# A change to a kernel

A Trainium2 kernel in raw Bass for eight cores. Each change is traced through the code before it is run; then its result is given, and at the end why.

## The inputs

From the reference program:

~~~python
kernel_name = 'mk_decoder_preln_d1_seqx_r2_6950f6'
~~~

The reference program's inputs, by name, type and shape, before any split over the cores:

~~~text
x: float32 [16, 100, 512]
ctx_1024: float32 [16, 722, 512]
L0_attn_qkv_w: float32 [1536, 512]
L0_attn_qkv_b: float32 [1536]
L0_attn_out_w: float32 [512, 512]
L0_attn_out_b: float32 [512]
L0_attn_decay_alpha: float32 [16]
L0_xattn_W_qkv: float32 [512, 1536]
L0_xattn_W_proj: float32 [512, 512]
L0_xattn_b_proj: float32 [512]
L0_ffn_router_w: float32 [16, 512]
L0_ffn_router_b: float32 [16]
L0_ffn_expert_w: float32 [16, 512, 512]
~~~

## The kernel

This version passes the check below. Parts that the changes do not touch are left out, as marked.

~~~python
from contextlib import ExitStack
import concourse.bass as bass
from concourse import mybir
F32 = mybir.dt.float32
F16 = mybir.dt.float16
ALU = mybir.AluOpType
ACT = mybir.ActivationFunctionType
AX = mybir.AxisListType
P = 128
NCORES = 8
B, T, D = 16, 100, 512
LB = B // NCORES
NTK = LB * T
S = 722
H, HD = 16, 32
E = 16
KD = D // P
HB = P // HD
NC = -(-S // P)
CS = [min(P, S - c * P) for c in range(NC)]
SH = S // 2
VW = 2 * HD + 1
NU = LB * KD
NSTEP = NU * NC
SROWS = 3 * HD
PADQ = P - T
WS = 64.0
SCALE = float(HD) ** -0.5
LN_EPS = 1e-5
EPS = 1e-10
BIG = 3.0e38
PR = 4
PV_LAG = PR - 1
NRAW = 4
ESLOTS = 7
BANKS = 8
WARM_UP = 20
IDLE_PRODUCTS = 3
PIECES = [("qkv", 0, KD), ("qkv", 1, KD), ("qkv", 2, KD), ("ctx0", 0, KD // 2), ("ctx0", 1, KD // 2), ("xqkv", 1, KD),
          ("xqkv", 2, KD), ("wo", 0, KD), ("xqkv", 0, KD), ("ctx1", 0, KD // 2), ("ctx1", 1, KD // 2), ("wp", 0, KD)]
PIECES += [("expert", e, KD) for e in range(E)]
CHUNKS = [(i, kd) for i, (_, _, n) in enumerate(PIECES) for kd in range(n)]
PIECE = {(name, k): i for i, (name, k, _) in enumerate(PIECES)}
def chunks_to(piece):
    return sum(n for _, _, n in PIECES[:piece + 1])
def chunks_of(piece):
    return range(chunks_to(piece) - PIECES[piece][2], chunks_to(piece))
NH = 7
STEPS = [(u, c) for u in range(NU) for c in range(NC)]
STD_AT, NORM_AT, TURN_AT, ROUTE_AT = (5, 2), (5, 3), (5, 4), (6, 0)
def after(step, n):
    return STEPS[STEPS.index(step) + n]
IDLE_AT = ((5, 1), (5, 2), (5, 3))
POINTS = [f"M{j}" for j in range(HB + 1)] + STEPS
DEALT = [
    ("M0", 2, [("K", 4, 0), ("K", 4, 1)]),
    ("M4", 1, [("K", 5, 0)]),
    ((0, 0), 2, [("K", 5, 1), ("V", 1, 0), ("K", 6, 0), ("K", 6, 1), ("K", 7, 0), ("K", 7, 1)]),
    ((2, 0), 3, [("V", 1, 1), ("V", 1, 2), ("V", 1, 3), ("V", 1, 4), ("V", 1, 5)]), ((4, 3), KD, [("X", 0)]),
    (TURN_AT, 1, [("T", 0)]), (ROUTE_AT, 1, [("R", 0)]), ((6, 1), 2, [("E", 0), ("E", 1), ("E", 2)]),
    ((7, 1), 1, [("G", 0), ("I", 0)]), ((7, 3), 2, [("E", 3)]),
]
FILL_AT = {}
for _point, _units in (
        ("F1", [("K", 0, 0), ("K", 0, 1)]), ("F2", [("K", 1, 0)]), ("F3", [("K", 1, 1)]), ("F4", [("V", 0, 0)]),
        ("F5", [("V", 0, 1)]), ("F6", [("V", 0, 2)]), ("F7", [("V", 0, 3)]), ("F8", [("V", 0, 4), ("K", 2, 0)]),
        ("F9", [("K", 2, 1)]), ("F10", [("K", 3, 0), ("K", 3, 1), ("V", 0, 5)])):
    FILL_AT[_point] = [(unit, 0, 1) for unit in _units]
for _first, _parts, _units in DEALT:
    _i = POINTS.index(_first)
    for _k, _unit in enumerate(_units):
        for _part in range(_parts):
            FILL_AT.setdefault(POINTS[_i + _k * _parts + _part], []).append((_unit, _part, _parts))
for _point, _units in (
        ("tail1", [("E", 4)]), ("tail2", [("X", 1)]), ("tail3", [("E", 5)]), ("tail4", [("T", 1), ("E", 6)]),
        ("tail5", [("R", 1)]), ("tail6", [("G", 1), ("I", 1)])):
    FILL_AT[_point] = [(unit, 0, 1) for unit in _units]
EVACUATE_AT = {}
for _point, _units in FILL_AT.items():
    for _unit, _part, _parts in _units:
        if _part == _parts - 1:
            _at = (POINTS + ["tail1"])[POINTS.index(_point) + 1] if _point in POINTS else _point
            EVACUATE_AT.setdefault(_at, []).append(_unit)
FILL = [unit for units in FILL_AT.values() for unit, part, _ in units if part == 0]
FILL_NO = {unit: i for i, unit in enumerate(FILL)}
TURNED = [u for u in FILL if u[0] in "KVT"]
LATER = [u for u in FILL if u[0] != "E"]
SPLIT_AT = {}
ON_POOL = {i for i, (piece, _) in enumerate(CHUNKS) if PIECES[piece][0].startswith("ctx")}
for _unit, _piece in enumerate([PIECE["wp", 0]] + [PIECE["expert", e] for e in range(NH)]):
    for _c, _chunk in zip((2, 3, 4, 5) if _unit == KD else (1, 3, 4, 5), chunks_of(_piece)):
        SPLIT_AT.setdefault((_unit, _c), []).append(_chunk)
HALF_BANKS = (2, 3, 4, 5, 6, 7, 2)
FULL = list(range(NH, E))
EBANKS = (0, 4, 6, 2)
def decoder_layer(nc, x_in, ctx_in, qkv_w, out_w, xqkv_w, xproj_w, router_w, expert_w, qk_bias, row_bias, decay,
                  ident_in, dist_in, ones_in, y_out):
    gate_dram = nc.dram_tensor("gate_scratch", [LB, E, T], F32, kind="Internal").ap()
    with ExitStack() as stack:
        base = -(-nc.sbuf_base // 64) * 64
        room = nc.sbuf_usable_end - base - 128
        stack.enter_context(nc.sbuf_tensor("slab", [P, room], mybir.dt.uint8))
        cursor = [base]
        def at(name, shape, dt):
            n = mybir.dt.size(dt)
            for s in shape[1:]:
                n *= s
            t = nc.alloc_sbuf_tensor_at(name, shape, dt, offset=cursor[0])
            cursor[0] += -(-n // 32) * 32
            assert cursor[0] <= base + room, (name, cursor[0] - base - room)
            return t
        def pair(name, shape):
            return at(name + "_hi", shape, F16), at(name + "_lo", shape, F16)
        def ring(name, n, shape, dt):
            return [at(f"{name}{i}", shape, dt) for i in range(n)]
        def sem(name):
            return stack.enter_context(nc.semaphore(name))
# ... lines 118 to 123 left out
        X = at("X", [T, LB, D], F32)
        xn = ring("xn", LB, [T, D], F32)
        x2e = xn
        nT_hi, nT_lo = pair("nT", [P, KD, NTK])
        attT_hi, attT_lo = pair("attT", [P, KD, NTK])
        qx_hi, qx_lo = pair("qx", [P, KD, NTK])
        router_raw = at("router_raw", [P, KD, E], F32)
        rT_hi, rT_lo = pair("rT", [P, KD, E])
# ... lines 132 to 146 left out
        raw = ring("raw", NRAW, [P, KD * D], F32)
        wop_hi, wop_lo = pair("wop", [P, KD, D])
        ew = [None] * ESLOTS
        first = cursor[0]
# ... lines 151 to 154 left out
        ctx_hi[1], ctx_lo[1] = pair("ctx1", [P, KD, S])
        gateB = at("gateB", [P, E, NTK], F32)
        assert cursor[0] <= end
        cursor[0] = first
# ... lines 159 to 180 left out
        cursor[0] = first
        acc = at("acc", [P, KD, NTK], F32)
        tmp = ring("tmp", 2, [P, KD, NTK], F32)
        assert cursor[0] <= end
        cursor[0] = end
# ... lines 186 to 188 left out
        KS = ring("KS", 2, [SROWS + 1, HB, 2, S], F16)
        QS = at("QS", [SROWS + 1, HB, KD, NTK], F16)
# ... lines 191 to 198 left out
        kbd = at("kbd", [P, KD, LB, HB, T], F32)
        qT = at("qT", [P, KD, NTK], F32)
        probs = ring("probs", LB, [T, KD, HB * T], F32)
        pT = ring("pT", LB, [T, KD, HB * T], F32)
# ... lines 203 to 207 left out
        psum = stack.enter_context(nc.psum_tensor("psum", [P, BANKS, 512], F32))
# ... lines 209 to 219 left out
            def __init__(self, n):
                self.bn, self.var, self.log, self.rec, self.shift, self.xn, self.tr, self.hi, self.lo, self.bias = (
                    sem(f"ln{n}_{s}") for s in ("bn", "var", "log", "rec", "shift", "xn", "tr", "hi", "lo", "bias"))
# ... lines 223 to 234 left out
        nrm, att_rd, at_tr, at_hi, at_lo = sem("nrm"), sem("att_rd"), sem("at_tr"), sem("at_hi"), sem("at_lo")
# ... lines 236 to 239 left out
        STACK_DMAS = 3
        TOP_STEPS = 16
        def need(eng, s, v):
            if v > 0:
                eng.wait_ge(s, v)
        def filled(eng, unit):
            if unit[0] == "E":
                eng.wait_ge(plain_ev, unit[1] + 1)
            else:
                eng.wait_ge(fill_free, LATER.index(unit) + 1)
        def is_split(eng, piece, kd=None):
            kd = PIECES[piece][2] - 1 if kd is None else kd
            chunks = range(chunks_to(piece - 1) + kd + 1)
            mine = [c for c in chunks if CHUNKS[c][0] == piece]
            if any(c in ON_POOL for c in mine):
                eng.wait_ge(split_lo_pool, sum(c in ON_POOL for c in chunks))
            if any(c not in ON_POOL for c in mine):
                eng.wait_ge(split_lo, sum(c not in ON_POOL for c in chunks))
        def expert_read(eng, e):
            if e < NH:
                eng.wait_ge(half_mm, e + 1)
            else:
                eng.wait_ge(e_mm, e - NH + 1)
        def add_no(e, b=None):
            return b * NH + e if e < NH else (LB - 1) * NH + e
        def normalisation(eng, st, b):
            if st is ln1 and b == 1:
                eng.wait_ge(ln1_xn1, 1)
            else:
                eng.wait_ge(st.xn, b + 1)
        def keys_stacked(eng):
            for p in (NU // 2 - 2, NU // 2 - 1):
                eng.wait_ge(ks_ld[p], 16 * STACK_DMAS)
        def raw_of(piece):
            n = PIECES[piece][2]
            w = S if n < KD else D
            return raw[piece % NRAW][:, 0:n * w].rearrange("p (k n) -> p k n", k=n)
        def split_of(piece):
            name, k, n = PIECES[piece]
            if name == "qkv":
                return wqkv_hi[:, k], wqkv_lo[:, k]
            if name == "xqkv":
                return wx[k][0][:], wx[k][1][:]
            if name == "expert":
                return ew[k % ESLOTS][0][:], ew[k % ESLOTS][1][:]
            if name in ("wo", "wp"):
                return wop_hi[:], wop_lo[:]
            b = int(name[-1])
            return ctx_hi[b][:, k * n:(k + 1) * n, :], ctx_lo[b][:, k * n:(k + 1) * n, :]
        def split_place_free(eng, piece):
# ... lines 290 to 302 left out
            elif name == "expert":
                last = {1: [("K", KD - 1, 1), ("V", 0, NC - 1)], 2: [("K", NU - 1, 1)], 4: [("V", LB - 1, NC - 1)],
                        5: [("K", NU - 1, 1), ("V", LB - 1, NC - 1)]}[k]
                eng.wait_ge(fill_mm, max(FILL_NO[unit] for unit in last) + 1)
        def first_of_engine(chunk):
            return not any((c in ON_POOL) == (chunk in ON_POOL) for c in chunks_of(CHUNKS[chunk][0]) if c < chunk)
        def weight_scale(piece):
            return 1.0 if PIECES[piece][0].startswith("ctx") else WS
        def split3(hi_a, lo_a, hi_b, lo_b):
            return ((hi_a, hi_b), (hi_a, lo_b), (lo_a, hi_b))
        def bank(i, n=P, cols=512):
            return psum[0:n, i, 0:cols]
        def blocks(i, n=P, k=KD, width=P):
            return psum[0:n, i, 0:k * width].rearrange("p (k w) -> p k w", w=width)
        def tokens(b):
            return slice(b * T, b * T + T)
        def fill_bank(unit):
            return FILL_NO[unit] % 2
        def score_bank(m, f2):
            return (4, 6, 2, 4)[m] + f2
        def turn_bank(m, f2):
            return (6, 2, 4, 6)[m] + f2
        ATTEND_BANK, OUT_BANK, LN2_BANK, Q_BANKS, WARM_UP_BANK = 2, 4, 6, (2, 3, 4, 5), 7
        def max_bank(h):
            return (2, 4, 6, 2)[h] if h < HB else 2
# ... lines 328 to 330 left out
            def load(piece):
                if piece >= NRAW:
                    is_split(sp, piece - NRAW)
                name, k, n = PIECES[piece]
                src = {"qkv": qkv_w, "xqkv": xqkv_w, "expert": expert_w, "wo": out_w, "wp": xproj_w,
                       "ctx0": ctx_in[0], "ctx1": ctx_in[1]}[name]
                src = src[k] if name in ("qkv", "xqkv", "expert") else src
                if name.startswith("ctx"):
                    src = src[:, k * n:(k + 1) * n, :]
                sp.dma_start(raw_of(piece), src).then_inc(raw_ld[piece % NRAW], 16)
# ... lines 341 to 354 left out
            def stack_queries():
                for r, part in enumerate((qx_hi, qx_lo, qx_hi)):
                    sp.dma_start(QS[HD * r:HD * r + HD, :, :, :], part[:]).then_inc(qs_ld, 16)
            def stack_keys(p):
                filled(sp, ("K", 2 * p + 1, 1))
                if p >= 2:
                    sp.wait_ge(st_mm, (2 * p - 2) * NC)
                two = slice(2 * p % 4, 2 * p % 4 + 2)
                for r, part in enumerate((k_hi, k_hi, k_lo)):
                    sp.dma_start(KS[p % 2][HD * r:HD * r + HD, :, :, :], part[:, two, :]).then_inc(ks_ld[p], 16)
# ... lines 365 to 374 left out
            def load_next():
                if nxt[0] < len(PIECES):
                    load(nxt[0])
                    nxt[0] += 1
            def send_gates(b):
                filled(sp, ("G", b))
                sp.dma_start(gate_dram[b], gateT[b][:]).then_inc(gate_out, 16)
                sp.wait_ge(gate_out, 16 * (b + 1))
                for part in range(2):
                    es = slice(part * NH, NH if part == 0 else E)
                    sp.dma_start(gateB[:, es, tokens(b)],
                                 gate_dram[b][es, :].partition_broadcast(P)).then_inc(gate_ld[b][part], 16)
# ... lines 387 to 411 left out
            def add_bias(st, b, bias):
                normalisation(pool, st, b)
                pool.tensor_tensor(X[:, b, :], X[:, b, :], bias, ALU.add).then_inc(st.bias, 1)
            def scale_probs(m):
                b, hf = m // 2, m % 2
                pool.wait_ge(s1_rec, m + 1)
                heads = slice(hf * H // 2, (hf + 1) * H // 2)
                pr = probs[b][:].rearrange("q f (j k) -> q (f j) k", j=HB)[:, heads, :]
                pool.tensor_tensor(pr, pr, sm_sum[b][:, heads].unsqueeze(2).to_broadcast([T, H // 2, T]),
                                   ALU.mult).then_inc(s1_nrm, 1)
            def split(chunk):
                piece, kd = CHUNKS[chunk]
                if chunk not in ON_POOL:
                    return
                if first_of_engine(chunk):
                    split_place_free(pool, piece)
                pool.wait_ge(split_hi, chunk + 1)
                hi, lo = split_of(piece)
                pool.tensor_tensor(lo[:, kd, :], raw_of(piece)[:, kd, :], hi[:, kd, :],
                                   ALU.subtract).then_inc(split_lo_pool, 1)
# ... lines 432 to 451 left out
            def add_parts(u):
                pool.wait_ge(nrm, 3 * u + 3)
                need(pool, at_tr, u - 1)
                pool.tensor_tensor(att2[u % 2][:], av_hi[:], av_lo[:], ALU.add).then_inc(att_rd, 1)
# ... lines 456 to 467 left out
            def add_expert(i, cols):
                need(pool, e_add, i)
                a = acc[:, :, cols]
                t = tmp[i % 2][:, :, 0:cols.stop - cols.start]
                pool.tensor_tensor(a, a, t, ALU.add).then_inc(e_add, 1)
# ... lines 473 to 490 left out
        def _(act):
            def split(chunk):
                piece, kd = CHUNKS[chunk]
                if chunk == 0:
                    act.wait_ge(first_ld, 16)
                elif kd == 0 or chunk == KD // 2:
                    act.wait_ge(raw_ld[piece % NRAW], 16 * (piece // NRAW + 1))
                if kd == 0:
                    split_place_free(act, piece)
                last = act.activation(split_of(piece)[0][:, kd, :], raw_of(piece)[:, kd, :], ACT.Copy,
                                      scale=weight_scale(piece))
                last.then_inc(split_hi, 1)
            def split_piece(name, k=0):
                for chunk in chunks_of(PIECE[name, k]):
                    split(chunk)
            def inverse_std(st, b):
                act.wait_ge(st.var, b + 1)
                act.activation(log_var[:, b:b + 1], mv[:, b, 1:2], ACT.Ln, bias=eps_col[0:T, 0:1]).then_inc(st.log, 1)
                act.wait_ge(st.log, b + 1)
                act.activation(rstd[:, b:b + 1], log_var[:, b:b + 1], ACT.Exp, scale=-0.5).then_inc(st.rec, 1)
            def normalised(st, b):
                act.wait_ge(st.shift, b + 1)
                act.activation(xn[b][:], X[:, b, :], ACT.Identity, bias=shift[:, b:b + 1],
                               scale=rstd[:, b:b + 1]).then_inc(st.xn, 1)
            def turned_hi(st, b, bk):
                act.wait_ge(st.tr, b + 1)
                act.activation(nT_hi[:, :, tokens(b)], blocks(bk, width=T), ACT.Copy).then_inc(st.hi, 1)
            act.preload_act_table_set("natural_log_exp_and_others")
            act.wait_ge(eps_set, 1)
# ... lines 520 to 533 left out
            def qk_out(i):
                act.wait_ge(qk_mm, i + 1)
                src = psum[:, 4 + i % 4, 0:NTK]
                if i < KD:
                    act.activation(qT[:, i, :], src, ACT.Identity, bias=qkb_col[:, i:i + 1],
                                   scale=1.0 / WS).then_inc(qk_ev, 1)
                    return
                for j in range(HB // 2):
                    r = slice(HD * j, HD * j + HD)
                    last = act.activation(kbd[r, i - KD, :, j, :], src[r, :].rearrange("p (b t) -> p b t", b=LB),
                                          ACT.Identity, bias=qkb_col[r, i:i + 1], scale=1.0 / WS)
                last.then_inc(k_ev, 1)
# ... lines 546 to 558 left out
            def exponentials(m):
                b, hf = m // 2, m % 2
                act.wait_ge(s1_max, m + 1)
                for h in range(hf * H // 2, (hf + 1) * H // 2):
                    pr = probs[b][:, h // HB, (h % HB) * T:(h % HB + 1) * T]
                    last = act.activation(pr, pr, ACT.Exp, bias=sm_max[b][:, h:h + 1], accum_out=sm_sum[b][:, h:h + 1])
                last.then_inc(s1_exp, 1)
            def turned_probs(m):
                b, hf = m // 2, m % 2
                for f2 in range(2):
                    act.wait_ge(pT_tr, 2 * m + f2 + 1)
                    act.activation(pT[b][:, 2 * hf + f2, :], bank(turn_bank(m, f2), T, HB * T),
                                   ACT.Copy).then_inc(pT_ev, 1)
            def attended_hi(b):
                act.wait_ge(o1_mm, b + 1)
                act.activation(attT_hi[:, :, tokens(b)], blocks(ATTEND_BANK + b, width=T), ACT.Copy).then_inc(o1_hi, 1)
            def evacuate(point):
                for unit in EVACUATE_AT.get(point, []):
# ... lines 577 to 598 left out
                    else:
                        act.activation(nT_hi[:, :, tokens(unit[1])], blocks(bk, width=T), ACT.Copy).then_inc(fill_hi, 1)
            split_piece("xqkv", 1)
            exponentials(0)
# ... lines 603 to 631 left out
            for f in range(KD):
                act.wait_ge(q_mm, f + 1)
                act.activation(qx_hi[:, f, :], bank(Q_BANKS[f], P, NTK), ACT.Copy, scale=1.0 / WS).then_inc(q_hi, 1)
            evacuate("F10")
            act.wait_ge(ident_ld, 16)
            act.activation(ident16[:], ident[0:T, 0:T], ACT.Copy).then_inc(ident_set, 1)
            def max_out(u):
                b, f = u // KD, u % KD
                act.wait_ge(max_tr, u + 1)
                act.activation(QS[SROWS:SROWS + 1, :, f, tokens(b)],
                               psum[SROWS:SROWS + 1, 2, 0:HB * T].rearrange("o (j t) -> o j t", j=HB),
                               ACT.Copy).then_inc(max_ev, 1)
            def attended_again_hi(u):
                b, f = u // KD, u % KD
                act.wait_ge(at_tr, u + 1)
                act.activation(attT_hi[:, f, tokens(b)], psum[:, 6 + u % 2, 300:300 + T], ACT.Copy).then_inc(at_hi, 1)
            def gate_exp(b):
                act.wait_ge(top_dve, b * TOP_STEPS + 2)
                act.activation(ex[:, b, :], ex[:, b, :], ACT.Exp).then_inc(lg_exp, 1)
# ... lines 651 to 653 left out
            for n in range(NSTEP):
# ... lines 655 to 660 left out
                act.activation(P_hi[r][0:m, 0:HB * T], bank(4 + n % 2, m, HB * T), ACT.Exp, scale=SCALE)
                act.activation(P32[r][0:m, :], bank(4 + n % 2, m, HB * T), ACT.Exp, scale=SCALE).then_inc(p_exp, 1)
                evacuate((u, c))
                if c == 5 and u > 0:
# ... lines 665 to 683 left out
        def _(dve):
            def split(chunk):
                piece, kd = CHUNKS[chunk]
                if chunk in ON_POOL:
                    return
                if first_of_engine(chunk):
                    split_place_free(dve, piece)
                dve.wait_ge(split_hi, chunk + 1)
                hi, lo = split_of(piece)
                dve.scalar_tensor_tensor(out=lo[:, kd, :], in0=raw_of(piece)[:, kd, :], scalar=weight_scale(piece),
                                         in1=hi[:, kd, :], op0=ALU.mult, op1=ALU.subtract).then_inc(split_lo, 1)
            def split_piece(name, k=0):
                for chunk in chunks_of(PIECE[name, k]):
                    split(chunk)
            def statistics(st, b):
                dve.bn_stats(stats[:, b, :], X[:, b, :]).then_inc(st.bn, 1)
                dve.wait_ge(st.bn, b + 1)
                dve.bn_aggr(mv[:, b, :], stats[:, b, :]).then_inc(st.var, 1)
            def scale_shift(st, b):
                dve.wait_ge(st.rec, b + 1)
                dve.scalar_tensor_tensor(out=shift[:, b:b + 1], in0=mv[:, b, 0:1], scalar=-1.0, in1=rstd[:, b:b + 1],
                                         op0=ALU.mult, op1=ALU.mult).then_inc(st.shift, 1)
            def turned_lo(st, b, bk):
                dve.wait_ge(st.hi, b + 1)
                dve.scalar_tensor_tensor(out=nT_lo[:, :, tokens(b)], in0=blocks(bk, width=T), scalar=1.0,
                                         in1=nT_hi[:, :, tokens(b)], op0=ALU.mult, op1=ALU.subtract).then_inc(st.lo, 1)
            dve.memset(qx_hi[:], 0.0).then_inc(zeros_set, 1)
            dve.wait_ge(x_ld, 16)
# ... lines 712 to 735 left out
            def keys_out(i):
                dve.wait_ge(qk_mm, i + 1)
                for j in range(HB // 2, HB):
                    r = slice(HD * j, HD * j + HD)
                    last = dve.tensor_scalar(kbd[r, i - KD, :, j, :],
                                             psum[r, 4 + i % 4, 0:NTK].rearrange("p (b t) -> p b t", b=LB), 1.0 / WS,
                                             qkb_col[r, i:i + 1], ALU.mult, ALU.add)
                last.then_inc(k_ev2, 1)
            def v_out(b):
                dve.wait_ge(v_mm, b + 1)
                dve.scalar_tensor_tensor(out=V1[b][:], in0=bank(b, T), scalar=1.0 / WS, in1=vb_row, op0=ALU.mult,
                                         op1=ALU.add).then_inc(v_ev, 1)
            dve.wait_ge(rows_ld, 16)
            def half(hf):
                return slice(hf * H // 2, (hf + 1) * H // 2)
            def by_head(b):
                return probs[b][:].rearrange("q f (j k) -> q (f j) k", j=HB)
            def logits(m):
                b, hf = m // 2, m % 2
                dve.wait_ge(s1_mm, m + 1)
                f, bk = slice(2 * hf, 2 * hf + 2), score_bank(m, 0)
                dve.scalar_tensor_tensor(out=probs[b][:, f, :], in0=psum[0:T, bk:bk + 2, 0:HB * T], scalar=SCALE,
                                         in1=decay_bias[:, f, :], op0=ALU.mult, op1=ALU.add).then_inc(s1_t, 1)
                dve.wait_ge(s1_t, m + 1)
                dve.tensor_reduce(sm_max[b][:, half(hf)], by_head(b)[:, half(hf), :], AX.X, ALU.max,
                                  negate=True).then_inc(s1_max, 1)
            def invert_sums(m):
                b, hf = m // 2, m % 2
                dve.wait_ge(s1_exp, m + 1)
                dve.reciprocal(sm_sum[b][:, half(hf)], sm_sum[b][:, half(hf)]).then_inc(s1_rec, 1)
            def attended_lo(b):
                dve.wait_ge(o1_hi, b + 1)
                dve.scalar_tensor_tensor(out=attT_lo[:, :, tokens(b)], in0=blocks(ATTEND_BANK + b, width=T), scalar=1.0,
                                         in1=attT_hi[:, :, tokens(b)], op0=ALU.mult, op1=ALU.subtract).then_inc(o1_lo, 1)
            def residual(b, src, bias, done):
                dve.wait_ge(bias, b + 1)
                dve.scalar_tensor_tensor(out=X[:, b, :], in0=src, scalar=1.0 / WS, in1=X[:, b, :], op0=ALU.mult,
                                         op1=ALU.add).then_inc(done, 1)
                dve.wait_ge(done, b + 1)
# ... lines 775 to 787 left out
            def evacuate(point):
                for unit in EVACUATE_AT.get(point, []):
# ... lines 790 to 796 left out
                    if kind == "K":
# ... lines 798 to 800 left out
                        cols = slice(SH * hf, SH * hf + SH)
                        last = dve.scalar_tensor_tensor(out=k_lo[:, u % 4, cols], in0=bank(bk, P, SH), scalar=1.0 / WS,
                                                        in1=k_hi[:, u % 4, cols], op0=ALU.mult, op1=ALU.subtract)
                    elif kind == "V":
# ... lines 805 to 809 left out
                    elif kind == "T":
                        cols = tokens(unit[1])
                        last = dve.scalar_tensor_tensor(out=nT_lo[:, :, cols], in0=blocks(bk, width=T), scalar=1.0,
                                                        in1=nT_hi[:, :, cols], op0=ALU.mult, op1=ALU.subtract)
                    elif kind == "X":
                        b = unit[1]
                        dve.wait_ge(ln2.bias, b + 1)
                        last = dve.scalar_tensor_tensor(out=X[:, b, :], in0=bank(bk, T), scalar=1.0 / WS,
                                                        in1=X[:, b, :], op0=ALU.mult, op1=ALU.add)
                    elif kind == "R":
                        b = unit[1]
                        last = dve.scalar_tensor_tensor(out=lg[:, b, 0:E], in0=bank(bk, T, E), scalar=1.0 / WS,
                                                        in1=rb_row, op0=ALU.mult, op1=ALU.add)
                    elif kind == "G":
                        last = dve.tensor_copy(gateT[unit[1]][:], bank(bk, E, T))
                    else:
                        keys_stacked(dve)
                        last = dve.tensor_copy(acc[:, :, tokens(unit[1])], blocks(bk, width=T))
                    last.then_inc(fill_free, 1)
                    if kind == "X":
                        filled(dve, unit)
                        statistics(ln3, unit[1])
            keys_out(4)
# ... lines 833 to 861 left out
            dve.wait_ge(out_mm, 1)
            residual(0, bank(OUT_BANK, T), ln1.bias, res1)
            statistics(ln2, 0)
            evacuate("F6")
            attended_lo(1)
            evacuate("F7")
            dve.wait_ge(out_mm, 2)
            residual(1, bank(OUT_BANK + 1, T), ln1.bias, res1)
            statistics(ln2, 1)
            for b in range(LB):
# ... lines 872 to 876 left out
            for f in range(KD):
                dve.wait_ge(q_hi, f + 1)
                dve.scalar_tensor_tensor(out=qx_lo[:, f, :], in0=bank(Q_BANKS[f], P, NTK), scalar=1.0 / WS,
                                         in1=qx_hi[:, f, :], op0=ALU.mult, op1=ALU.subtract).then_inc(q_lo, 1)
            evacuate("F10")
            def maximum(h):
                dve.wait_ge(max_mm, h + 1)
                bk = max_bank(h)
                dve.tensor_reduce(negm[:, h:h + 1], psum[0:T, bk:bk + 2, 0:SH], AX.XY, ALU.max,
                                  negate=True).then_inc(max_rd, 1)
            def normalise(u):
                pv = psum[0:T, 6 + u % 2, 0:HB * VW].rearrange("q (j w) -> q j w", w=VW)
                dve.wait_ge(pv_mm, (u + 1) * NC)
                need(dve, att_rd, u)
                dve.reciprocal(rden[:].unsqueeze(2), pv[:, :, HD:HD + 1]).then_inc(nrm, 1)
                dve.wait_ge(nrm, 3 * u + 1)
                scale = rden[:].unsqueeze(2).to_broadcast([T, HB, HD])
                dve.tensor_tensor(av_hi[:], pv[:, :, 0:HD], scale, ALU.mult).then_inc(nrm, 1)
                dve.tensor_tensor(av_lo[:], pv[:, :, HD + 1:VW], scale, ALU.mult).then_inc(nrm, 1)
            def attended_again_lo(u):
                b, f = u // KD, u % KD
                dve.wait_ge(at_hi, u + 1)
                dve.scalar_tensor_tensor(out=attT_lo[:, f, tokens(b)], in0=psum[:, 6 + u % 2, 300:300 + T], scalar=1.0,
                                         in1=attT_hi[:, f, tokens(b)], op0=ALU.mult, op1=ALU.subtract).then_inc(at_lo, 1)
            chained = [0]
            def chain(ins):
                chained[0] += 1
                ins.then_inc(top_dve, 1)
                dve.wait_ge(top_dve, chained[0])
            def share(b, i):
                return gsum[:, b, i:i + 1].to_broadcast([T, E])
            def largest_logits(b):
                lg_b = lg[:, b, 0:E]
                filled(dve, ("R", b))
                chain(dve.max(top8[:, b, :], lg[:, b, :]))
                chain(dve.tensor_tensor(ex[:, b, :], lg_b, top8[:, b, 2:3].to_broadcast([T, E]), ALU.subtract))
                chain(dve.match_replace(rep[:, b, :], top8[:, b, :], lg[:, b, :], -BIG))
                chain(dve.tensor_tensor(mask[:, b, :], rep[:, b, 0:E], lg_b, ALU.not_equal))
            def router_softmax(b):
                ex_b = ex[:, b, :]
                dve.wait_ge(lg_exp, b + 1)
                chain(dve.tensor_reduce(gsum[:, b, 0:1], ex_b, AX.X, ALU.add))
                chain(dve.reciprocal(gsum[:, b, 1:2], gsum[:, b, 0:1]))
                chain(dve.tensor_tensor(ex_b, ex_b, share(b, 1), ALU.mult))
                chain(dve.tensor_tensor(ex_b, ex_b, mask[:, b, :], ALU.mult))
                chain(dve.tensor_reduce(gsum[:, b, 2:3], ex_b, AX.X, ALU.add))
            def gates(b):
                ex_b = ex[:, b, :]
                chain(dve.tensor_scalar(gsum[:, b, 2:3], gsum[:, b, 2:3], EPS, None, ALU.add))
                chain(dve.reciprocal(gsum[:, b, 3:4], gsum[:, b, 2:3]))
                chain(dve.tensor_tensor(ex_b, ex_b, share(b, 3), ALU.mult))
                chain(dve.tensor_reduce(gsum[:, b, 4:5], ex_b, AX.X, ALU.add))
                chain(dve.tensor_scalar(gsum[:, b, 5:6], gsum[:, b, 4:5], EPS, WS, ALU.max, ALU.mult))
                chain(dve.reciprocal(gsum[:, b, 6:7], gsum[:, b, 5:6]))
                chain(dve.tensor_tensor(gate[:, b, :], ex_b, share(b, 6), ALU.mult))
            def residual_with_router(b):
                dve.tensor_scalar(gsum[:, b, 5:6], gsum[:, b, 4:5], EPS, None, ALU.mult).then_inc(x2e_set, 1)
                dve.wait_ge(x2e_set, 2 * b + 1)
                dve.tensor_scalar(x2e[b][:], X[:, b, :], gsum[:, b, 5:6], None, ALU.add).then_inc(x2e_set, 1)
# ... lines 936 to 964 left out
            scale_shift(ln3, 1)
            evacuate("tail4")
            evacuate("tail5")
            largest_logits(1)
            router_softmax(1)
            gates(1)
            residual_with_router(1)
            evacuate("tail6")
            for e in range(NH, NH + 3):
                split_piece("expert", e)
# ... lines 975 to 979 left out
            for e in FULL:
# ... lines 981 to 983 left out
                if e < E - 1:
                    dve.wait_ge(e_mm, e - NH + 1)
                    src = psum[:, bk:bk + 2, 0:2 * NTK].rearrange("p k (f t) -> p k f t", f=2)
                    multiply(add_no(e), e, src, slice(0, NTK)).then_inc(e_mul, 1)
            for half in range(2):
                dve.wait_ge(e_mm, len(FULL) + half)
                g = gateB[:, E - 1, :].unsqueeze(1).to_broadcast([P, 2, NTK])
                ks = slice(2 * half, 2 * half + 2)
                i = add_no(E - 1)
                need(dve, e_add, i - 1)
                t = tmp[i % 2][:, ks, :]
                src = psum[:, EBANKS[(len(FULL) - 1) % 4] + half, 0:2 * NTK].rearrange("p (f t) -> p f t", f=2)
                dve.tensor_tensor(t, src, g, ALU.mult).then_inc(e_mul, 1)
                dve.wait_ge(e_mul, len(FULL) + half)
                dve.wait_ge(e_add, i)
                dve.tensor_tensor(acc[:, ks, :], acc[:, ks, :], t, ALU.add).then_inc(e_add, 1)
        @block.tensor
        def _(pe):
            def product(dst, stationary, moving, arrive=None, part=0, parts=1):
                n = 0
                for kd in range(KD):
                    if arrive is not None and n * parts // (3 * KD) == part:
                        arrive(kd)
                    for a, b in split3(*stationary(kd), *moving(kd)):
                        if n * parts // (3 * KD) == part:
                            mm = pe.matmul(dst, a, b, start=(n == 0), stop=(n == 3 * KD - 1), skip_group_check=parts > 1)
                        n += 1
                return mm
            def transposes(dst, src):
                for kd in range(KD):
                    last = pe.transpose(dst[:, kd, 0:T], src[0:T, kd * P:kd * P + P], ident[0:T, 0:T])
                return last
            def turn_tokens(st, b, bk):
                normalisation(pe, st, b)
                transposes(blocks(bk, width=T), xn[b]).then_inc(st.tr, 1)
            def arriving(name, k=0):
                return lambda kd: is_split(pe, PIECE[name, k], kd)
            def keep_warm(bk, operand, n):
                for _ in range(n):
                    pe.matmul(bank(bk, P, 2 * NTK), operand[:, 0, 0:P], operand[:, 0:2, :], start=True, stop=True)
            pe.wait_ge(zeros_set, 1)
            keep_warm(WARM_UP_BANK, qx_hi, WARM_UP)
            pe.wait_ge(ident_ld, 16)
            for b in range(LB):
                turn_tokens(ln1, b, 2 + b)
            pe.wait_ge(ln1.lo, LB)
            for i in range(2 * KD):
                need(pe, qk_ev, min(i - 3, KD))
                w, f = i // KD, slice(i % KD * P, i % KD * P + P)
                product(psum[:, 4 + i % 4, 0:NTK], lambda kd: (wqkv_hi[:, w, kd, f], wqkv_lo[:, w, kd, f]),
                        lambda kd: (nT_hi[:, kd, :], nT_lo[:, kd, :]),
                        arriving("qkv", w) if i % KD == 0 else None).then_inc(qk_mm, 1)
            def values(b):
                product(bank(b, T), lambda kd: (nT_hi[:, kd, tokens(b)], nT_lo[:, kd, tokens(b)]),
                        lambda kd: (wqkv_hi[:, 2, kd, :], wqkv_lo[:, 2, kd, :]),
                        arriving("qkv", 2) if b == 0 else None).then_inc(v_mm, 1)
            def scores(m):
                b, hf = m // 2, m % 2
                for f2 in range(2):
                    f = 2 * hf + f2
                    mm = pe.matmul(bank(score_bank(m, f2), T, HB * T), qT[:, f, tokens(b)],
                                   kbd[:, f, b, :, :].rearrange("p j t -> p (j t)"), start=True, stop=True)
                mm.then_inc(s1_mm, 1)
            def turn_probs(m):
                b, hf = m // 2, m % 2
                pe.wait_ge(s1_nrm, m + 1)
                pe.wait_ge(s1_t, min(m + 2, 4))
                need(pe, pT_ev, 2 if m == 3 else 0)
                for f2 in range(2):
                    for j in range(HB):
                        tr = pe.transpose(psum[0:T, turn_bank(m, f2), j * T:j * T + T],
                                          probs[b][:, 2 * hf + f2, j * T:j * T + T], ident[0:T, 0:T])
                    tr.then_inc(pT_tr, 1)
            def attend(b):
                pe.wait_ge(pT_ev, 4 * b + 4)
                pe.wait_ge(v_ev, b + 1)
                for f in range(KD):
                    for j in range(HB):
                        h = f * HB + j
                        mm = pe.matmul(psum[HD * j:HD * j + HD, ATTEND_BANK + b, f * T:f * T + T],
                                       V1[b][:, h * HD:h * HD + HD], pT[b][:, f, j * T:j * T + T], start=True, stop=True)
                mm.then_inc(o1_mm, 1)
            def project_out(b):
                pe.wait_ge(o1_lo, b + 1)
                pe.wait_ge(pT_ev, 6)
                product(bank(OUT_BANK + b, T), lambda kd: (attT_hi[:, kd, tokens(b)], attT_lo[:, kd, tokens(b)]),
                        lambda kd: (wop_hi[:, kd, :], wop_lo[:, kd, :]),
                        arriving("wo") if b == 0 else None).then_inc(out_mm, 1)
            def expert(e, dst, cols, half_done=None, part=0, parts=1):
                hi, lo = ew[e % ESLOTS]
                mm = None
                for nb in range(KD):
                    if nb * parts // KD != part:
                        continue
                    n = slice(nb * P, nb * P + P)
                    mm = product(dst(nb), lambda kd: (hi[:, kd, n], lo[:, kd, n]),
                                 lambda kd: (nT_hi[:, kd, cols], nT_lo[:, kd, cols]))
                    if half_done is not None and nb == KD // 2 - 1:
                        mm.then_inc(half_done, 1)
                return mm
            def fill(point):
                for unit, part, parts in FILL_AT.get(point, []):
                    i, bk, kind = FILL_NO[unit], fill_bank(unit), unit[0]
                    if i >= 2:
                        filled(pe, FILL[i - 2])
                    if kind == "K":
                        _, u, hf = unit
                        b, f = u // KD, slice(u % KD * P, u % KD * P + P)
                        cols = slice(SH * hf, SH * hf + SH)
                        is_split(pe, PIECE[f"ctx{b}", 1])
                        is_split(pe, PIECE["xqkv", 1])
                        mm = product(bank(bk, P, SH), lambda kd: (wx[1][0][:, kd, f], wx[1][1][:, kd, f]),
                                     lambda kd: (ctx_hi[b][:, kd, cols], ctx_lo[b][:, kd, cols]), None, part, parts)
                    elif kind == "V":
                        _, b, c = unit
                        cols = slice(c * P, c * P + CS[c])
                        is_split(pe, PIECE[f"ctx{b}", 1])
                        is_split(pe, PIECE["xqkv", 2])
                        mm = product(bank(bk, CS[c]), lambda kd: (ctx_hi[b][:, kd, cols], ctx_lo[b][:, kd, cols]),
                                     lambda kd: (wx[2][0][:, kd, :], wx[2][1][:, kd, :]), None, part, parts)
                    elif kind == "X":
                        b = unit[1]
                        is_split(pe, PIECE["wp", 0])
                        mm = product(bank(bk, T), lambda kd: (attT_hi[:, kd, tokens(b)], attT_lo[:, kd, tokens(b)]),
                                     lambda kd: (wop_hi[:, kd, :], wop_lo[:, kd, :]),
                                     lambda kd: pe.wait_ge(at_lo, b * KD + kd + 1), part, parts)
                    elif kind == "T":
                        pe.wait_ge(ln3.xn, unit[1] + 1)
                        mm = transposes(blocks(bk, width=T), xn[unit[1]])
                    elif kind == "R":
                        b = unit[1]
                        filled(pe, ("T", b))
                        pe.wait_ge(router_split, 2)
                        mm = product(bank(bk, T, E), lambda kd: (nT_hi[:, kd, tokens(b)], nT_lo[:, kd, tokens(b)]),
                                     lambda kd: (rT_hi[:, kd, :], rT_lo[:, kd, :]))
                    elif kind == "G":
                        b = unit[1]
                        pe.wait_ge(top_dve, (b + 1) * TOP_STEPS)
                        mm = pe.transpose(bank(bk, E, T), gate[:, b, :], ident[0:T, 0:T])
                    elif kind == "I":
                        pe.wait_ge(x2e_set, 2 * unit[1] + 2)
                        mm = transposes(blocks(bk, width=T), x2e[unit[1]])
                    else:
                        e = unit[1]
                        filled(pe, ("T", 0))
                        is_split(pe, PIECE["expert", e])
                        mm = expert(e, lambda nb: psum[:, bk, nb * T:nb * T + T], tokens(0), None, part, parts)
                    if part == parts - 1:
                        mm.then_inc(fill_mm, 1)
# ... lines 1133 to 1166 left out
            for f in range(KD):
                w = slice(f * P, f * P + P)
                product(bank(Q_BANKS[f], P, NTK), lambda kd: (wx[0][0][:, kd, w], wx[0][1][:, kd, w]),
                        lambda kd: (nT_hi[:, kd, :], nT_lo[:, kd, :]),
                        arriving("xqkv", 0) if f == 0 else None).then_inc(q_mm, 1)
            fill("F10")
            def scores_for_max(h):
                u = h // HB
                b, f, j = u // KD, u % KD, h % HB
                if j == 0:
                    pe.wait_ge(ks_ld[u // 2], 16 * STACK_DMAS)
                need(pe, max_rd, h if h >= HB else h - HB + 2)
                need(pe, max_ev, u)
                for i in range(2):
                    mm = pe.matmul(bank(max_bank(h) + i, T, SH), QS[0:SROWS, j, f, tokens(b)],
                                   KS[u // 2 % 2][0:SROWS, j, u % 2, SH * i:SH * i + SH], start=True, stop=True)
                mm.then_inc(max_mm, 1)
            def turn_max(u):
                if u == 0:
                    pe.wait_ge(ident_set, 1)
                pe.wait_ge(max_rd, (u + 1) * HB)
                for j in range(HB):
                    mm = pe.matmul(psum[SROWS:SROWS + 1, 2, j * T:j * T + T], negm[:, u * HB + j:u * HB + j + 1],
                                   ident16[:], start=True, stop=True)
                mm.then_inc(max_tr, 1)
            def weighted_values(n):
                u, c = n // NC, n % NC
                b, f = u // KD, u % KD
                m, r = CS[c], n % PR
                if n == 0:
                    pe.wait_ge(pad_set, 2 + 2 * PR)
                if f == 0:
                    filled(pe, ("V", b, c))
                if c == 0:
                    need(pe, at_lo, u - 1)
                pe.wait_ge(p_los, n + 1)
                for j in range(HB):
                    h, o, q = f * HB + j, j * VW, slice(j * T, j * T + P)
                    pe.matmul(psum[:, 6 + u % 2, o:o + VW], P_hi[r][0:m, q], VA[b][0:m, c, h, :],
                              start=(c == 0 and j == 0), stop=False, skip_group_check=True)
                    mm = pe.matmul(psum[:, 6 + u % 2, o:o + HD + 1], P_lo[r][0:m, q], VA[b][0:m, c, h, 0:HD + 1],
                                   start=False, stop=(c == NC - 1), skip_group_check=True)
                mm.then_inc(pv_mm, 1)
            def turn_attended(u):
                pe.wait_ge(att_rd, u + 1)
                pe.transpose(psum[:, 6 + u % 2, 300:300 + T], att2[u % 2][:].rearrange("q j d -> q (j d)"),
                             ident[0:T, 0:T]).then_inc(at_tr, 1)
            pe.wait_ge(qs_ld, 16 * STACK_DMAS)
            for j in range(HB):
                scores_for_max(j)
                fill(f"M{j}")
            turn_max(0)
            fill("M4")
            pe.wait_ge(ones_ld, 32)
            for n in range(NSTEP):
                u, c = n // NC, n % NC
                b, f, m = u // KD, u % KD, CS[c]
                if c == 0:
                    pe.wait_ge(max_ev, u + 1)
                need(pe, p_exp, n - 1)
                for j in range(HB):
                    mm = pe.matmul(psum[0:m, 4 + n % 2, j * T:j * T + T],
                                   KS[u // 2 % 2][:, j, u % 2, c * P:c * P + m], QS[:, j, f, tokens(b)],
                                   start=True, stop=True)
                mm.then_inc(st_mm, 1)
                if c < HB and u + 1 < NU:
                    scores_for_max((u + 1) * HB + c)
                if c == 5 and u > 0:
                    turn_attended(u - 1)
                if n >= PV_LAG:
                    weighted_values(n - PV_LAG)
                fill((u, c))
                if (u, c) in IDLE_AT:
                    filled(pe, FILL[FILL_NO["T", 0] - 2])
                    keep_warm(fill_bank(("T", 0)), nT_hi, IDLE_PRODUCTS)
                if c == HB - 1 and u + 1 < NU:
                    turn_max(u + 1)
            for n in range(NSTEP - PV_LAG, NSTEP):
                weighted_values(n)
            fill("tail1")
            turn_attended(NU - 1)
            for i in range(2, 6):
                fill(f"tail{i}")
            pe.wait_ge(at_lo, NU)
            for e in range(NH):
                if e == 2:
                    fill("tail6")
                bk = HALF_BANKS[e]
                if bk in HALF_BANKS[:e]:
                    pe.wait_ge(half_mul, HALF_BANKS.index(bk) + 1)
                is_split(pe, PIECE["expert", e])
                expert(e, lambda nb: psum[:, bk, nb * T:nb * T + T], tokens(1)).then_inc(half_mm, 1)
            for i, e in enumerate(FULL):
                bk = EBANKS[i % 4]
                if i >= 4:
                    pe.wait_ge(e_mul, i - 3)
                elif bk == 0:
                    pe.wait_ge(fill_free, len(LATER))
                    pe.wait_ge(plain_ev, NH)
                else:
                    pe.wait_ge(half_mul, max(k + 1 for k, bank in enumerate(HALF_BANKS) if bank in (bk, bk + 1)))
                is_split(pe, PIECE["expert", e])
                expert(e, lambda nb: psum[:, bk + nb // 2, nb % 2 * NTK:nb % 2 * NTK + NTK], slice(0, NTK),
                       e_mm if e == E - 1 else None).then_inc(e_mm, 1)
def kernel(x, ctx_1024, L0_attn_qkv_w, L0_attn_qkv_b, L0_attn_out_w, L0_attn_out_b, L0_attn_decay_alpha,
           L0_xattn_W_qkv, L0_xattn_W_proj, L0_xattn_b_proj, L0_ffn_router_w, L0_ffn_router_b, L0_ffn_expert_w):
    import numpy as np
    import concourse.bacc as bacc
    from concourse.bass_utils import run_bass_kernel_spmd
    def whole(a):
        return np.ascontiguousarray(np.asarray(a))
    def by_rows(w, parts=1):
        w = np.asarray(w).reshape(KD, P, parts, -1).transpose(2, 1, 0, 3)
        return whole(w if parts > 1 else w[0])
    def repeated(a, n):
        return np.broadcast_to(np.asarray(a), (n,) + np.asarray(a).shape)
    def heads_inside(w):
        return np.asarray(w).reshape(D, KD, HB, HD).transpose(0, 1, 3, 2).reshape(D, D)
    qkv_b = np.asarray(L0_attn_qkv_b)
    xq, xk, xv = np.split(np.asarray(L0_xattn_W_qkv), 3, axis=1)
    tokens = np.arange(T, dtype=np.float32)
    shared = {
        "qkv_w": by_rows(np.asarray(L0_attn_qkv_w).T, 3),
        "out_w": by_rows(np.asarray(L0_attn_out_w).T),
        "xqkv_w": by_rows(np.concatenate([heads_inside(xq), heads_inside(xk), xv], axis=1), 3),
        "xproj_w": by_rows(L0_xattn_W_proj),
# ... lines 1293 to 1306 left out
    a = {n: nc.dram_tensor(n, v.shape, mybir.dt.from_np(v.dtype), kind="ExternalInput").ap() for n, v in maps[0].items()}
    y = nc.dram_tensor("y", (P, KD, NTK), F32, kind="ExternalOutput").ap()
# ... lines 1309 to 1314 left out
~~~

## The check

Each version is built for the chip and then run in the instruction-level simulator with its race detector on. The run must end, and the outputs must be finite and agree with the reference within bounds. A version can fail by a data race, a semaphore race, a deadlock, NaN or inf, wrong values, a read of memory that it has not written, or a refusal by the build. The simulator fills memory that was never written with NaN and refuses most reads of bytes that still belong to an earlier tile. The race detector takes semaphore waits and drains, with what follows from them, as order. Queue order serves between TensorE's matmuls and transposes, except in the row-tile case below; on another engine it does not order a compute instruction's write after an earlier compute instruction's read, whatever the distance. It also counts as data races, when nothing orders them, two engines on one PSUM bank and 32-partition quadrant, reads included; two matmuls from different row tiles of one tiling mode into one bank and quadrant; and two Pool instructions in which different Q7 cores both read or both write the same 16 partitions, the cores being counted from each operand's start partition. A wait on an engine's compute instruction covers its earlier compute instructions. Most reads of SBUF or PSUM bytes last written under another tensor's name are refused, padding included.

## Change 1, to the kernel above

~~~diff
--- before.py
+++ after.py
@@ -35,7 +35,7 @@
 ESLOTS = 7
 BANKS = 8
 WARM_UP = 20
-IDLE_PRODUCTS = 3
+IDLE_PRODUCTS = 5
 PIECES = [("qkv", 0, KD), ("qkv", 1, KD), ("qkv", 2, KD), ("ctx0", 0, KD // 2), ("ctx0", 1, KD // 2), ("xqkv", 1, KD),
           ("xqkv", 2, KD), ("wo", 0, KD), ("xqkv", 0, KD), ("ctx1", 0, KD // 2), ("ctx1", 1, KD // 2), ("wp", 0, KD)]
 PIECES += [("expert", e, KD) for e in range(E)]
@@ -50,7 +50,8 @@
 STD_AT, NORM_AT, TURN_AT, ROUTE_AT = (5, 2), (5, 3), (5, 4), (6, 0)
 def after(step, n):
     return STEPS[STEPS.index(step) + n]
-IDLE_AT = ((5, 1), (5, 2), (5, 3))
+IDLE_AT = {(5, 1): ("T", 0), (5, 2): ("T", 0), (5, 3): ("T", 0), (5, 5): ("R", 0)}
+IDLE_TAIL = {"tail4": (("T", 1), 10), "tail6": (("G", 1), 8)}
 POINTS = [f"M{j}" for j in range(HB + 1)] + STEPS
 DEALT = [
     ("M0", 2, [("K", 4, 0), ("K", 4, 1)]),
@@ -1211,6 +1212,9 @@
                 pe.wait_ge(att_rd, u + 1)
                 pe.transpose(psum[:, 6 + u % 2, 300:300 + T], att2[u % 2][:].rearrange("q j d -> q (j d)"),
                              ident[0:T, 0:T]).then_inc(at_tr, 1)
+            def warm_until(unit, n):
+                filled(pe, FILL[FILL_NO[unit] - 2])
+                keep_warm(fill_bank(unit), attT_hi, n)
             pe.wait_ge(qs_ld, 16 * STACK_DMAS)
             for j in range(HB):
                 scores_for_max(j)
@@ -1237,8 +1241,7 @@
                     weighted_values(n - PV_LAG)
                 fill((u, c))
                 if (u, c) in IDLE_AT:
-                    filled(pe, FILL[FILL_NO["T", 0] - 2])
-                    keep_warm(fill_bank(("T", 0)), nT_hi, IDLE_PRODUCTS)
+                    warm_until(IDLE_AT[u, c], IDLE_PRODUCTS)
                 if c == HB - 1 and u + 1 < NU:
                     turn_max(u + 1)
             for n in range(NSTEP - PV_LAG, NSTEP):
@@ -1246,10 +1249,13 @@
             fill("tail1")
             turn_attended(NU - 1)
             for i in range(2, 6):
+                if f"tail{i}" in IDLE_TAIL:
+                    warm_until(*IDLE_TAIL[f"tail{i}"])
                 fill(f"tail{i}")
             pe.wait_ge(at_lo, NU)
             for e in range(NH):
                 if e == 2:
+                    warm_until(*IDLE_TAIL["tail6"])
                     fill("tail6")
                 bk = HALF_BANKS[e]
                 if bk in HALF_BANKS[:e]:
~~~

### Trace

1. Hunks in order.
 - `IDLE_PRODUCTS` goes from 3 to 5.
 - `IDLE_AT` becomes a dict: three points with unit ("T",0), plus the new point (5,5) with ("R",0). `IDLE_TAIL` adds ("T",1) with 10 products and ("G",1) with 8.
 - `warm_until(unit, n)` is new. It waits for `FILL[FILL_NO[unit] - 2]`, then runs `keep_warm` into `fill_bank(unit)` (PSUM bank 0 or 1). Its operand is `attT_hi`, where it was `nT_hi`.
 - The step loop calls it at the `IDLE_AT` points, after `fill((u, c))`.
 - The tail calls it before tail4 and, inside the expert loop at e == 2, before tail6.

2. Legality of the products. `keep_warm` issues `pe.matmul(bank(bk, P, 2 * NTK), operand[:, 0, 0:P], operand[:, 0:2, :], start=True, stop=True)`. `attT_hi` is an F16 pair of shape [P, KD, NTK] = [128, 4, 200], the same as `nT_hi`. The stationary operand is 128x128, the moving one 128x400, and the output 400 fp32, 1600 bytes inside one 2 KiB bank. The Trainium skill's TensorE page limits N to 512. Legal, and no SBUF growth.

3. Order of units, which sets the waits. With KD = 4, NU = 8 and NC = 6, X0 has four parts at (4,3), (4,4), (4,5), (5,0). T0 is at (5,4) and R0 at (6,0). V(1,1) to V(1,5) take 15 steps from (2,0), the last ending at (4,2). `FILL` therefore ends ..., V(1,5), X0, T0, R0, E0, E1, E2, G0, I0, E3, E4, X1, E5, T1, E6, R1, G1, I1. The waits are V(1,5) for T0, X0 for R0, X1 for T1 and E6 for G1.

4. Does a bank get overwritten while a unit in it is still unread? At (5,1) to (5,3) the bank is that of V(1,5), already evacuated by the wait; X0 lies in the other bank. At (5,5) the bank is X0's. X0 finished at (5,0) and is evacuated at (5,1), and `filled` waits for that DVE read. T0, perhaps still being read, has the other parity. At tail4 the bank is X1's, drained; E5 is in the other. At tail6 it is E6's, and the wait is `plain_ev` 7. The following fill starts its own group with `start=(n == 0)` or a transpose, so the junk is overwritten. PE queue order serves between these matmuls, which all use full-height row tiles or transposes of the same bank in turn. No conflict.

5. Can the new waits deadlock? Each of T1, G1 and R0 would wait for the very same unit in `fill` through `if i >= 2: filled(pe, FILL[i - 2])`. The wait only moves earlier. At (5,5) X0's evacuation is a DVE matter at point (5,1), with `ln2.bias` from Pool; T0's fill at (5,4) already depends on X0 through normalisation. At tail4 and tail6 nothing is issued by PE between the moved wait and the fill except junk products. No cycle.

6. Now the operand: who writes `attT_hi` in this phase? `attended_again_hi(u)` on ACT: `act.wait_ge(at_tr, u + 1)` and then a write to `attT_hi[:, f, tokens(b)]` with b = u // 4, f = u % 4. The products read f = 0 and 1, all 200 columns. Relevant writes are u = 0, 1 (columns 0 to 99) and u = 4, 5 (columns 100 to 199).

7. First trips, (5,1) to (5,3), n = 31 to 33. Writes for u = 0, 1 precede: `need(pe, at_lo, u - 1)` was passed in weighted_values at u = 4, c = 0 with value 3, and `attended_again_lo` waits for `at_hi`. Columns 100 to 199 still hold the self-attention values, behind `pe.wait_ge(o1_lo, b + 1)`. The next write is u = 4, which needs `at_tr` 5. That increment comes from `turn_attended(4)`, which PE issues at `if c == 5 and u > 0` in step (5,5), after these reads. A wait on it covers PE's earlier instructions, so the write follows the reads. Ordered, whatever the product count.

8. Middle trip, (5,5), n = 35. PE's order within the step is: score matmuls with `st_mm` reaching 36; no `scores_for_max`, because c = 5 is not below 4; `turn_attended(4)`, raising `at_tr` to 5; `weighted_values(32)`, which is u = 5, c = 2 and waits `p_los` 33; no fill at (5,5); then `warm_until(("R",0), 5)`. So the increment that releases ACT is issued before the five products.
 ACT with `at_tr` at 5 runs `attended_again_hi(4)`: b = 1, f = 0, a write to `attT_hi[:, 0, 100:200]`. The products read `attT_hi[:, 0, 0:128]` as stationary and `attT_hi[:, 0:2, :]` as moving, so both overlap that write.

9. Does anything order the two? Read after write would need PE to wait for `at_hi` or `at_lo` 5, or a later ACT event. The waits between are `p_los` 33, which concerns step (5,2), and `fill_free` for X0, a DVE event at (5,1). `need(pe, p_exp, n - 1)` gave 34 at this step, which reaches ACT's step 33. `need(pe, at_lo, 5)` comes only with weighted_values(36), at n = 39. None covers the write.
 Write after read would need ACT to wait for the last product or a PE instruction after it. The printed wait is `at_tr` 5, whose increment precedes them, and `st_mm` of this step also precedes. A semaphore raised by a compute instruction covers its engine's earlier compute instructions, not later ones.
 The call site of `attended_again_hi` is in left-out lines after ACT's printed `if c == 5 and u > 0:`, matching PE's condition for `turn_attended(u - 1)`. Only a deferral past the `st_mm` of n = 36 would order it, and the printed branch speaks against that. The two accesses are unordered across engines.

10. Remaining places. In the tail, `turn_attended(7)` leads to a write at f = 3, outside 0:2. Writes for u = 4 and 5 lie behind `at_lo` 6, waited at u = 7, c = 0. X1 before tail4 also waits for `at_lo` up to 8. The tail reads are ordered and initialised. The u = 5 write at f = 1 needs `at_tr` 6, from step (6,5), after every in-loop product.

11. Weighing. The products' results are discarded, so output values are not at stake, and banks and waits hold. What remains is one fault: PE's read of `attT_hi` at (5,5) against ACT's write of columns 100 to 199 of f = 0, released by the transpose just before it. The forecast is that the race detector reports an SBUF data race there.

Verdict before the run: it fails with a data race (chance of passing: 5 in 100).

### Result

The version failed with a data race.

~~~text
RaceCondition: Single-core race (core 0)
WRITE(attT_hi_58) without proper synchronization with prior op READ(attT_hi_58) which is PE instruction #1169, but this WRITE is only synchronized with PE instructions through #1156.
Prior Instruction I-3417 :  PE Matmult out=[dt.float32@psum_set:[[4096, 128], [1, 400]]] in=[dt.float16@attT_hi_58_set:[[800, 128], [1, 400]], dt.float16@attT_hi_58_set:[[800, 128], [1, 128]]] start_tensor_calc=True stop_tensor_calc=True tile_size=(128, 128) tile_position=(0, 0) 
Current Instruction I-988 : ACT Activation wait:S[at_tr]>=5 out=[dt.float16@attT_hi_58_set+100:[[800, 128], [1, 100]]] in=[dt.float32@psum_set+3372:[[4096, 128], [1, 100]], 0, 1, 0] func=ActivationFunctionType.Copy  update:S[at_hi]++1
~~~

## Trying a fix

Steps 8 and 9 found it: PE #1169 is the last `keep_warm` product at (5,5), and ACT's `at_tr` 5 reaches only the transpose, #1156. The products must precede that increment; moving them needs no unprinted buffer's lifetime. The tail reads need no mending.

~~~diff
--- before.py
+++ after.py
@@ -1236,4 +1236,6 @@
                 if c < HB and u + 1 < NU:
                     scores_for_max((u + 1) * HB + c)
+                if (u, c) in IDLE_AT:
+                    warm_until(IDLE_AT[u, c], IDLE_PRODUCTS)
                 if c == 5 and u > 0:
                     turn_attended(u - 1)
@@ -1241,6 +1243,4 @@
                     weighted_values(n - PV_LAG)
                 fill((u, c))
-                if (u, c) in IDLE_AT:
-                    warm_until(IDLE_AT[u, c], IDLE_PRODUCTS)
                 if c == HB - 1 and u + 1 < NU:
                     turn_max(u + 1)
~~~

All `IDLE_AT` products now precede `turn_attended(4)`, so ACT's wait for `at_tr` 5 covers their reads. The points have no `fill` of their own, so bank order stays. The earlier wait for X0 at (5,5) adds no cycle, since T0 at (5,4) already depended on X0's evacuation. The reads at (5,1) still follow `at_lo` 3, waited at n = 27. The remaining risk is a tail fault that the first race hid; banks and waits there look sound. Chance of passing: 93 in 100.

The patched version passed the check.

The simulator run confirms that no race is reported with the products ahead of `turn_attended(4)`; the patched version was not run on a chip. The patch cures the fault by real order. It gives up overlap at (5,5): ACT's write now follows all five products. Moving only the (5,5) call would also do, since (5,1) to (5,3) were already ordered. No run tested those moves alone. The try's "must precede" names one of two orders: products placed behind a PE wait for `at_hi` 5, with the write thus ahead of them, would be ordered too. No run tested that either.

## Why change 1 failed

The deciding rule comes from the stated check: a wait on an engine's compute instruction covers it and its earlier compute instructions, never products queued behind it. In the passing kernel the products read `nT_hi`, and none stood at (5,5). By the code only the checker objects: ACT's write does not depend on the read, and the products land in a bank whose later fill restarts it.

The trace in hindsight. Steps 8 and 9 decided it and hold. Step 9 rested partly on left-out lines, the ACT call site of `attended_again_hi`; the message settles that doubt, since it places the write behind no PE instruction after the transpose. Steps 4 and 5 cleared the banks and the moved waits. The patched version keeps those waits, though it moves the in-loop calls ahead of `turn_attended` and `weighted_values`, and its pass supports both steps in the simulator. The trace named no second fault, and none showed.

To carry over. When filler matmuls are added or given a new operand, find every writer of that operand. Each write must be ordered against each filler read that it overlaps, on one side or the other: the filler waits for the write, or the write waits for something that follows the read, such as an increment raised by the last filler matmul or a later compute instruction of its engine. An increment from an instruction queued just before the fillers does not cover them.
